# A change to a kernel

A Trainium2 kernel in raw Bass for eight cores. Each change is traced through the code before it is run; then its result is given, and at the end why.

## The inputs

From the reference program:

~~~python
kernel_name = 'mk_early_fusion_d1_tok_img2048_r4_c209aa'
~~~

The reference program's inputs, by name, type and shape, before any split over the cores:

~~~text
x: float32 [8, 192, 64, 2]
txt: float32 [8, 128, 512]
L0_tok_log_dt: float32 [192]
L0_tok_B_ri: float32 [192, 64, 2]
L0_tok_inv_A_real: float32 [192, 64]
L0_tok_A_imag: float32 [192, 64]
L0_attn_Wq: float32 [512, 512]
L0_attn_Wk: float32 [512, 128]
L0_attn_Wv: float32 [512, 128]
L0_attn_Wo: float32 [512, 512]
L0_ffn_w1: float32 [2048, 512]
L0_ffn_b1: float32 [2048]
L0_ffn_w2: float32 [512, 2048]
L0_ffn_b2: float32 [512]
~~~

## The kernel

This version passes the check below. Parts that the changes do not touch are left out, as marked.

~~~python
from contextlib import ExitStack
import numpy as np
import concourse.bass as bass
from concourse import mybir
from concourse.alu_op_type import AluOpType as ALU
ACT = mybir.ActivationFunctionType
AX = mybir.AxisListType
F32 = mybir.dt.float32
BF16 = mybir.dt.bfloat16
I32 = mybir.dt.int32
CORES = 8
P = 128
TOK, TXT, D = 192, 128, 512
SEQ = TOK + TXT
TILES = ((0, P), (P, P), (2 * P, SEQ - 2 * P))
NT = len(TILES)
NS = 64
HEADS, KV, DK = 32, 8, 16
GQ = HEADS // KV
PAIRS = DK // 2
INNER = 2048
KC = D // P
IC = INNER // P
STEP = 32
BLOCKS = D // STEP
HALF = STEP // 2
TAB = TOK // 2
GROUPS, PART = TOK // 64, 16
PARTS = 64 // PART
# ... lines 30 to 40 left out
def spread(ap, axis, n):
    ap = ap.unsqueeze(axis)
    shape = list(ap.shape)
    shape[axis] = n
    return ap.to_broadcast(shape)
class Chain:
    def __init__(self, engine, sem):
        self.engine, self.sem, self.k = engine, sem, 0
    def link(self, ins):
        self.k += 1
        ins.then_inc(self.sem, 1)
    def wait(self, step=None):
        self.engine.wait_ge(self.sem, self.k if step is None else step)
def make_consts():
# ... lines 55 to 57 left out
    cos, sin = (np.tile(f(ang).astype(np.float32).T, (P // PAIRS, 1)) for f in (np.cos, np.sin))
    rope = np.stack([cos, sin, sin, cos], axis=1)
    ident = np.eye(P, dtype=np.float32)
    i = np.arange(P)
    hidden = lambda row, col: np.where(col > row, np.float32(NEG), np.float32(0))
# ... lines 63 to 66 left out
    order = np.zeros((P, P), np.float32)
    order[i, i - i % STEP + np.where(i % STEP < HALF, HALF + i % STEP, STEP - 1 - i % STEP)] = 1.0
    lower = (i % (2 * DK) < DK)
    halves = np.stack([lower, ~lower], axis=1).astype(np.float32)
    masks = np.concatenate([ident, above, above64, below, below64, order, halves], axis=1)
    return np.ascontiguousarray(rope.astype(np.float32)), np.ascontiguousarray(masks.astype(np.float32))
MASKS = P + 2 * (P + 64)
ORDER = MASKS
HALVES = ORDER + P
CONSTS = HALVES + 2
def lay_out(x, txt, L0_tok_log_dt, L0_tok_B_ri, L0_tok_inv_A_real, L0_tok_A_imag, L0_attn_Wq, L0_attn_Wk, L0_attn_Wv, L0_attn_Wo,
            L0_ffn_w1, L0_ffn_b1, L0_ffn_w2, L0_ffn_b2):
    arr = lambda a: np.asarray(a, dtype=np.float32)
    by_parts = lambda a: arr(a).reshape(GROUPS, PARTS, PART, -1).transpose(1, 2, 0, 3).reshape(arr(a).shape)
    modes = lambda a: by_parts(a).reshape(2, TAB, NS).transpose(0, 2, 1).reshape(P, TAB)
    log_dt = np.repeat(by_parts(L0_tok_log_dt).reshape(2, 1, TAB), NS, axis=1).reshape(P, TAB)
    parts = lambda a: [modes(a[..., 0]), modes(a[..., 1])]
    shared = [log_dt, modes(L0_tok_inv_A_real), modes(L0_tok_A_imag)] + parts(arr(L0_tok_B_ri))
    split = lambda w: np.ascontiguousarray(arr(w).reshape(KC, P, -1, PAIRS, 2).transpose(1, 0, 4, 2, 3).reshape(P, KC, 2, -1))
# ... lines 86 to 93 stand in the diff
    }
    maps = []
    for core in range(CORES):
        own = {"ssm": np.ascontiguousarray(np.stack(shared + parts(arr(x)[core]), axis=1)), "txt": np.ascontiguousarray(arr(txt)[core])}
        maps.append({**same, **own})
    return maps
MAGNITUDE = 0x7FFFFFFF
def state_space(nc, env, ssm_in, X, heads):
    with ExitStack() as ctx:
        sb = lambda n, s, d=F32: ctx.enter_context(nc.sbuf_tensor(n, s, d))
        sem = lambda n: ctx.enter_context(nc.semaphore(n))
        consts = env["consts"]
        raw = sb("ssm_raw", [P, 7, TAB])
# ... lines 107 to 109 left out
        pairs = ("EX", "PM", "PX", "CB", "NM", "NX", "M", "G", "TRI", "RR", "FF", "AA", "EMX", "SHX", "TS", "PQ", "QX", "Q")
        small, wide = sb("ssm_small", [P, len(single), TAB]), sb("ssm_pairs", [P, len(pairs), 2, TAB])
        S = {n: small[:, j, :] for j, n in enumerate(single)} | {n: wide[:, j] for j, n in enumerate(pairs)}
        RA = S["EX"][:, 1, :]
        power = sb("ssm_power", [P, TAB], I32)
        turned = sb("ssm_turned", [P, 4, TAB])
        quarters = sb("ssm_quarters", [P, 2])
        turns, blocks = sb("ssm_turns", [P, TAB]), sb("ssm_block_turns", [P, TAB])
        NV, NW = HALF + 1, BLOCKS // 2 + 1
        CHV = (slice(0, HALF // 2 + 1), slice(HALF // 2 + 1, NV))
        fv, fw = sb("ssm_fv", [P, 2, NV, TAB]), sb("ssm_fw", [P, 3, NW, TAB])
        rv, rw = sb("ssm_rv", [P, NV, TAB]), sb("ssm_rw", [P, NW, TAB])
# ... lines 122 to 158 stand in the diff
            go = nc.scalar.activation
            plus, minus = quarters[:, 0:1], quarters[:, 1:2]
            act.wait_ge(s_raw, 16)
            go(S["EX"], raw[:, 0:2, :], ACT.Exp).then_inc(s_ex, 1)
            act.wait_ge(s_rate, 1)
            def magnitudes_v(steps):
                for e in steps:
                    a = HALF + e if e < HALF else STEP - 1 - e
                    go(magv[:, e, :], S["ARA"], ACT.Exp, scale=float(a)).then_inc(s_magv, 1)
            magnitudes_v(range(EARLY))
# ... lines 169 to 174 left out
            for j, c in enumerate(CHV):
                for k in range(c.start, c.stop):
                    go(fv[:, 1, k, :], turns[:, :], ACT.Copy, scale=float(k)).then_inc(s_xv, 1)
                act.wait_ge(s_xv, c.stop)
                go(rv[:, c, :], fv[:, 1, c, :], ACT.Copy, bias=ROUND).then_inc(s_rv, 1)
            act.wait_ge(s_blocks, 1)
            for k in range(NW):
                go(fw[:, 1, k, :], blocks[:, :], ACT.Copy, scale=float(k)).then_inc(s_xw, 1)
            act.wait_ge(s_xw, NW)
# ... lines 184 to 188 left out
            go(turned[:, 0::3, :], S["AA"], ACT.Sin, scale=-TWO_PI, bias=plus).then_inc(s_coefsin, 1)
            act.wait_ge(s_av, 2)
            go(fv[:, 0], fv[:, 0], ACT.Sin, scale=-TWO_PI, bias=plus).then_inc(s_sv, 1)
            go(fv[:, 1], fv[:, 1], ACT.Sin, scale=-TWO_PI).then_inc(s_sv, 1)
            act.wait_ge(s_aw, 1)
            go(fw[:, 2], fw[:, 0], ACT.Sin, scale=TWO_PI, bias=minus).then_inc(s_sw, 1)
            go(fw[:, 1], fw[:, 1], ACT.Sin, scale=-TWO_PI).then_inc(s_sw, 1)
            act.wait_ge(s_sw, 1)
            go(fw[:, 0], fw[:, 0], ACT.Sin, scale=-TWO_PI, bias=plus).then_inc(s_sw, 1)
            magnitudes_v(range(EARLY, STEP))
# ... lines 199 to 212 stand in the diff
            g = lambda x: S[x] if isinstance(x, str) else x
            def tt(o, a, b, op):
                ch.link(nc.vector.tensor_tensor(g(o), g(a), g(b), op))
                return ch.k
            def ts(o, a, s1, s2, op0, op1=None):
                ch.link(nc.vector.tensor_scalar(g(o), g(a), s1, s2, op0) if op1 is None else nc.vector.tensor_scalar(g(o), g(a), s1, s2, op0, op1))
                return ch.k
            def stt(o, a, s, b, op0, op1):
                ch.link(nc.vector.scalar_tensor_tensor(out=g(o), in0=g(a), scalar=s, in1=g(b), op0=op0, op1=op1))
# ... lines 222 to 224 left out
            def statistics(t):
                ch.link(nc.vector.bn_stats(stats[:, t, :], X[:, t, :]))
# ... lines 227 to 285 left out
            nc.vector.tensor_tensor(turns[:, :], S["T0"], S["K1"], ALU.subtract).then_inc(s_turns, 1)
# ... lines 287 to 303 left out
            nc.vector.tensor_tensor(blocks[:, :], S["K32"], S["R32"], ALU.subtract).then_inc(s_blocks, 1)
# ... lines 305 to 308 left out
            def wrap(f, r, done):
                nc.vector.scalar_tensor_tensor(out=f, in0=r, scalar=ROUND, in1=f, op0=ALU.subtract, op1=ALU.subtract).then_inc(done, 1)
            def size(to, f, done):
                nc.vector.tensor_scalar(to.bitcast(I32), f.bitcast(I32), MAGNITUDE, None, ALU.bitwise_and).then_inc(done, 1)
# ... lines 313 to 320 left out
            nc.vector.tensor_tensor(S["FF"], S["TRI"], S["RR"], ALU.subtract).then_inc(s_coefph, 1)
            dve.wait_ge(s_coefph, 1)
            size(S["AA"], S["FF"], s_coefph)
            for j, c in enumerate(CHV):
                dve.wait_ge(s_rv, j + 1)
                wrap(fv[:, 1, c, :], rv[:, c, :], s_wv)
                dve.wait_ge(s_wv, j + 1)
                size(fv[:, 0, c, :], fv[:, 1, c, :], s_av)
# ... lines 329 to 335 left out
            ch.wait()
            tt("EMX", turned[:, 0:2, :], two("EM"), ALU.mult)
            last = stt("SHX", turned[:, 2:4, :], 2.0, two("SH"), ALU.mult, ALU.mult)
            ch.wait(last)
            last = tt("TS", "EMX", "SHX", ALU.add)
            ch.wait(last)
            tt("PQ", "TS", two(S["G"][:, 0, :]), ALU.mult)
            last = tt("QX", "TS", two(S["G"][:, 1, :]), ALU.mult)
            ch.wait(last)
            tt(S["Q"][:, 0, :], S["PQ"][:, 0, :], S["QX"][:, 1, :], ALU.subtract)
            tt(S["Q"][:, 1, :], S["PQ"][:, 1, :], S["QX"][:, 0, :], ALU.add)
            near, far = slice(0, HALF), slice(HALF, STEP)
            COS, SIN = 0, 1
            for n in (COS, SIN):
                dve.wait_ge(s_sv, n + 1)
                dve.wait_ge(s_magv, HALF)
                nc.vector.tensor_tensor(V[:, n, near, :], fv[:, n, 0:HALF, :], magv[:, near, :], ALU.mult).then_inc(s_v, 1)
            flat = lambda a: a.rearrange("p s k h -> p (s k) h")
            by = lambda j: spread(S["Q"][:, j], 1, 2 * NW)
            dve.wait_ge(s_sw, 3)
            ch.wait()
            tt(flat(A[:, :, :, :]), flat(fw[:, 0:2]), by(0), ALU.mult)
            products = tt(flat(B[:, :, :, :]), flat(fw[:, 1:3]), by(1), ALU.mult)
            dve.wait_ge(s_magv, STEP)
            nc.vector.tensor_tensor(V[:, COS, far, :], fv[:, COS, 1:NV, :], magv[:, far, :], ALU.mult).then_inc(s_v, 1)
# ... lines 361 to 367 stand in the diff
                dve.wait_ge(s_magw, BLOCKS)
                ch.wait(last)
                nc.vector.scalar_tensor_tensor(out=W[:, SIN, up, h], in0=W[:, SIN, up, h], scalar=-1.0, in1=magw[:, up, h], op0=ALU.mult, op1=ALU.mult).then_inc(s_w, 1)
                nc.vector.tensor_tensor(W[:, COS, :, h], W[:, COS, :, h], magw[:, :, h], ALU.mult).then_inc(s_w, 1)
# ... lines 372 to 417 stand in the diff
        self.s_in = [sem(f"s_heads_in{u}") for u in range(3)]
# ... lines 419 to 430 stand in the diff
        self.swap = sb("heads_swap", [P, P])
        self.parts = sb("rope_parts", [P, 3, 2, 2, SEQ], BF16)
    def store_part(self, engine, u, part):
        rows = self.scratch[u][:, part * DK:(part + 1) * DK, :].rearrange("h (c e) t -> h c (e t)", e=2)
        engine.dma_start(rows, self.parts[0:self.rows[u], u, part].rearrange("p e t -> p (e t)")).then_inc(self.s_stored[u], 16)
    def load(self, engine, u):
        engine.wait_ge(self.s_stored[u], 32)
        dst = self.k if u == 0 else self.q[:, (u - 1) * 16:u * 16]
        rows = self.scratch[u].rearrange("h c t -> c h t")
        both, high = (dst[DK:3 * DK], dst[0:DK]) if u == 0 else (dst[0:2 * DK], dst[2 * DK:3 * DK])
        engine.dma_start(both, rows).then_inc(self.s_in[u], 16)
        engine.dma_start(high, rows[0:DK]).then_inc(self.s_in[u], 16)
def project(nc, env, heads, X, signs):
    with ExitStack() as ctx:
        sb = lambda n, s, d=F32: ctx.enter_context(nc.sbuf_tensor(n, s, d))
        sem = lambda n: ctx.enter_context(nc.semaphore(n))
        consts, rope = env["consts"], env["rope"]
        ident = consts[:, 0:P]
        Z, zT = sb("ln1_z", [P, NT, D]), sb("ln1_zt", [P, KC, SEQ])
# ... lines 450 to 452 left out
        products, rot = sb("rope_products", [P, 4, SEQ]), sb("rope_sums", [P, 2, 2, SEQ])
        parts = heads.parts
        psE = [ctx.enter_context(nc.psum_tensor(f"psE{i}", [P, 2, 512], F32)) for i in range(2)]
        psV = ctx.enter_context(nc.psum_tensor("psV", [P, NT, KV, DK], F32))
        s_ln, s_var, s_rstd, s_z, s_zt, s_zout = (sem(n) for n in ("s_ln1", "s_ln1_var", "s_ln1_rstd", "s_z", "s_z_turned", "s_z_out"))
        s_power, s_qk, s_v = (sem(n) for n in ("s_ln1_power", "s_qk", "s_v"))
        s_prod, s_rot, s_hi, s_lo = (sem(n) for n in ("s_rope_products", "s_rope_sums", "s_rope_hi", "s_rope_lo"))
        UNITS = ((KV * PAIRS, "wk", 0), (P, "wq", 0), (P, "wq", P))
        psT = [psE[k // 2][:, k % 2, 0:SEQ] for k in range(KC)]
        CLOCK = 8
        block = ctx.enter_context(nc.Block())
        @block.sync
# ... lines 465 to 471 stand in the diff
                    heads.store_part(sp, u, part)
                if u == 1:
                    heads.load(sp, 0)
                    heads.load(sp, 1)
            sp.wait_ge(heads.s_in[0], 32)
            sp.wait_ge(heads.s_in[1], 32)
        @block.vector
        def _(dve):
            ch = Chain(dve, s_ln)
            ch.link(nc.vector.bn_stats(stats[:, 1, :], X[:, 1, :]))
# ... lines 482 to 484 left out
            for t in range(NT):
                r = TILES[t][1]
                nc.vector.tensor_scalar(Z[0:r, t, :], X[0:r, t, :], mv[0:r, t, 0:1], rstd[0:r, t:t + 1], ALU.subtract, ALU.mult).then_inc(s_z, 1)
# ... lines 488 to 490 left out
            for u, (rows, _, _) in enumerate(UNITS):
                dve.wait_ge(s_qk, u + 1)
                dve.wait_ge(env["s_rope"], 16)
                if u == 0:
                    for j in range(4):
                        half = slice((j % 2) * rows, (j % 2 + 1) * rows)
                        nc.vector.tensor_tensor(products[0:rows, j, :], psE[0][half, 0, 0:SEQ], rope[half, j, :], ALU.mult).then_inc(s_prod, 1)
# ... lines 498 to 502 left out
                nc.vector.tensor_tensor(rot[0:rows, u % 2, 0, :], products[0:rows, 0, :], products[0:rows, 1, :], ALU.subtract).then_inc(s_rot, 1)
                nc.vector.tensor_tensor(rot[0:rows, u % 2, 1, :], products[0:rows, 2, :], products[0:rows, 3, :], ALU.add).then_inc(s_rot, 1)
                for eo in range(2):
                    dve.wait_ge(s_rot, 2 * u + eo + 1)
                    dve.wait_ge(s_hi, 2 * u + eo + 1)
                    nc.vector.tensor_tensor(parts[0:rows, u, 1, eo], rot[0:rows, u % 2, eo], parts[0:rows, u, 0, eo], ALU.subtract).then_inc(s_lo, 1)
        @block.gpsimd
        def _(pool):
# ... lines 511 to 518 left out
            for odd in range(2):
                ones = slice(DK * (1 - odd), DK * (1 - odd) + DK)
# ... lines 521 to 524 left out
        def _(act):
# ... lines 526 to 528 left out
            for k in (0, 2):
                act.wait_ge(s_zt, k + 1)
                nc.scalar.copy(zT[:, k, :], psT[k]).then_inc(s_zout, 1)
            for u, (rows, _, _) in enumerate(UNITS):
# ... lines 533 to 536 left out
                for eo in range(2):
                    act.wait_ge(s_rot, 2 * u + eo + 1)
                    nc.scalar.copy(parts[0:rows, u, 0, eo], rot[0:rows, u % 2, eo]).then_inc(s_hi, 1)
            nc.scalar.activation(warm[:, :], ident[:, 0:1], ACT.Exp)
            act.wait_ge(s_v, 1)
# ... lines 542 to 546 left out
        def _(pe):
# ... lines 548 to 550 left out
            for t, (t0, r) in enumerate(TILES):
                pe.wait_ge(s_z, t + 1)
                for k in range(KC):
                    mm = nc.tensor.transpose(psT[k][:, t0:t0 + r], Z[0:r, t, k * P:(k + 1) * P], ident[0:r, 0:r])
                    if t == NT - 1:
                        mm.then_inc(s_zt, 1)
            pe.wait_ge(s_zout, KC)
            for u, (rows, name, c0) in enumerate(UNITS):
                if u == 2:
                    pe.wait_ge(s_prod, 4)
                if u == 0:
                    for k in range(KC):
                        for eo in range(2):
                            mm = nc.tensor.matmul(psE[0][eo * rows:(eo + 1) * rows, 0, 0:SEQ], env[name][:, k, eo, :], zT[:, k, :],
                                                  start=(k == 0), stop=(k == KC - 1))
                else:
                    for eo in range(2):
                        for k in range(KC):
                            mm = nc.tensor.matmul(psE[u % 2][:, eo, 0:SEQ], env[name][:, k, eo, c0:c0 + P], zT[:, k, :],
                                                  start=(k == 0), stop=(k == KC - 1))
                mm.then_inc(s_qk, 1)
            for t, (t0, r, p0) in enumerate(((0, P, 0), (P, P, 0), (2 * P, 64, 0), (2 * P, 64, 64))):
                for k in range(KC):
                    mm = nc.tensor.matmul(psV[p0:p0 + r, min(t, 2)].rearrange("p g d -> p (g d)"), zT[:, k, t0:t0 + r], env["wv"][:, k, :],
                                          start=(k == 0), stop=(k == KC - 1))
            mm.then_inc(s_v, 1)
def project_heads(nc, env, k, done=None, tiles=range(NT)):
    for t in tiles:
        t0, r = TILES[t]
        for p0 in range(0, P, r):
            mm = nc.tensor.matmul(env["banks"][t][p0:p0 + r, :], env["att"][:, k, t0:t0 + r], env["wo"][:, k, :], start=(k == 0), stop=(k == KC - 1))
        if done is not None:
            mm.then_inc(done, 1)
def attention(nc, env, heads, X, signs):
    with ExitStack() as ctx:
        sb = lambda n, s, d=F32: ctx.enter_context(nc.sbuf_tensor(n, s, d))
        sem = lambda n: ctx.enter_context(nc.semaphore(n))
        consts, maskb, identb = env["consts"], env["maskb"], env["identb"]
# ... lines 589 to 591 left out
        R, RM = heads.ROWS, heads.ROWS + 2
# ... lines 593 to 604 left out
        s_use, s_free, s_split, s_mh = sem("s_small_bank_full"), sem("s_small_bank_free"), sem("s_split"), sem("s_max_parts")
        s_mrow, s_kk, s_exp, s_part = [sem(f"s_max_rows{i}") for i in range(KV)], sem("s_scores"), sem("s_exp"), sem("s_max_high")
        s_nd, s_odd, s_den, s_num, s_swap, s_rden, s_att = (
            sem(n) for n in ("s_weighted", "s_odd_part", "s_den", "s_num", "s_den_in_place", "s_rden", "s_att"))
        block = ctx.enter_context(nc.Block())
        UNITS, LATER = 5, SEQ - P
# ... lines 611 to 621 left out
                    tiles.append(("last", g // 2))
# ... lines 623 to 628 left out
        def _(sp):
            heads.load(sp, 2)
            for g in range(KV):
                sp.wait_ge(s_free, number[("turn", g)] + 1)
                rows = q[R:RM, GQ * g:GQ * g + GQ]
                sp.dma_start(rows[:, :, 0:2 * P], mT[:, g, :]).then_inc(s_mrow[g], 16)
                sp.dma_start(rows[:, :, 2 * P:SEQ].rearrange("r (u e) t -> r u e t", e=2), mT2[:, g, :].rearrange("p (e t) -> p e t", e=2)).then_inc(s_mrow[g], 16)
            b1_in, b2_in = env["bias_in"]
            sp.dma_start(env["b1"][:, :], b1_in.partition_broadcast(P)).then_inc(env["s_bias"], 16)
            sp.dma_start(env["b2"][:, :], b2_in.partition_broadcast(P)).then_inc(env["s_bias"], 16)
            for half in range(2):
                rows, c = slice(half * P // 2, (half + 1) * P // 2), half * INNER // 2
                sp.dma_start(env["b1_halves"][rows, :], b1_in[c:c + INNER // 2].partition_broadcast(P // 2)).then_inc(env["s_bias"], 16)
            for g in range(KV):
                sp.wait_ge(s_mrow[g], 32)
        @block.tensor
        def _(pe):
# ... lines 646 to 655 left out
            def maxima(g, unit):
# ... lines 657 to 659 left out
                if unit == 0:
                    for h in range(GQ):
                        nc.tensor.matmul(o[:, h * P:(h + 1) * P], qr[:, GQ * g + h, 0:P], k[:, g, 0:P], start=(h == 0), stop=False, skip_group_check=True)
                    mm = nc.tensor.matmul(o[:, :].rearrange("p (h k) -> p h k", h=GQ), identb[:, :], spread(hide, 1, GQ), start=False, stop=True, skip_group_check=True)
                elif unit < 3:
                    for h in range(2):
                        nc.tensor.matmul(o[:, h * 2 * P:(h + 1) * 2 * P], qr[:, head + h, P:2 * P], k[:, g, 0:2 * P], start=(h == 0), stop=False, skip_group_check=True)
                    mm = nc.tensor.matmul(o[:, :].rearrange("p (h k) -> p h k", h=2)[:, :, P:2 * P], identb[:, :], spread(hide, 1, 2), start=False, stop=True, skip_group_check=True)
                else:
                    nc.tensor.matmul(o[:, 2 * P:SEQ], identb[:, :], hide2, start=True, stop=False, skip_group_check=True)
                    for h in range(2):
                        mm = nc.tensor.matmul(o[64 * h:64 * h + 64, 0:SEQ], qr[:, head + h, 2 * P:SEQ], k[:, g, :], start=False, stop=(h == 1), skip_group_check=True)
                mm.then_inc(s_use, 1)
            def turn(g):
# ... lines 674 to 676 left out
                for t in range(2):
                    mm = nc.tensor.transpose(o[0:2 * GQ, t * P:(t + 1) * P], mh[:, g, t].rearrange("p r h -> p (r h)"), identb[:, :])
# ... lines 679 to 688 left out
            def last_scores(m):
                o = score_bank("last", m)[:, 0:256].rearrange("p (j t) -> p j t", j=4)
                nc.tensor.matmul(o, identb[:, :], spread(hideT2, 1, 4), start=True, stop=False, skip_group_check=True)
                for j in range(4):
                    for h in range(2):
                        head = 2 * GQ * m + 2 * j + h
                        mm = nc.tensor.matmul(o[64 * h:64 * h + 64, j, :], kk[:, head // GQ, 2 * P:SEQ], q[:, head, 2 * P:SEQ],
                                              start=False, stop=(j == 3), skip_group_check=True)
                mm.then_inc(s_kk, 1)
            def weighted(g):
# ... lines 699 to 703 left out
                for part in range(2):
                    c, cols = (slice(0, SEQ), slice(LATER, 512)) if part == 0 else (slice(P, SEQ), slice(0, LATER))
# ... lines 706 to 869 left out
class Signs:
    CHUNK = 1024
    RING = 8
    CHUNKS = 2 * D * INNER // (P * CHUNK)
    DURING_PROJECTION, BEFORE_LAYERS = (2, 1, 2), 14
    def __init__(self, nc, sb, sem, w1, w2):
        self.nc = nc
        self.w1, self.w2 = sb("w1_signs", [P, KC, INNER], BF16), sb("w2_signs", [P, IC, D], BF16)
        half = self.CHUNKS // 2
        self.stage, self.sizes = sb("w_stage", [P, self.RING, self.CHUNK]), sb("w_sizes", [P, 2, half])
        self.s_load = [sem(f"s_w_loaded{i}") for i in range(self.RING)]
        self.s_sign, self.s_size = sem("s_w_signs"), sem("s_w_sizes")
        flat = lambda w: w.rearrange("p k n -> p (k n)")
        columns = [slice(i * self.CHUNK, (i + 1) * self.CHUNK) for i in range(half)]
        self.sources = [flat(w)[:, c] for w in (w1, w2) for c in columns]
        self.places = [flat(w[:, :, :])[:, c] for w in (self.w1, self.w2) for c in columns]
# ... lines 886 to 894 left out
        w, half = self.stage[:, i % self.RING, :], self.CHUNKS // 2
# ... lines 896 to 898 left out
    def __init__(self, nc, sb, sem):
        self.nc, self.s_fill = nc, sem("s_numbers")
        self.root, self.invert, self.sum_eps = (sb("number_" + n, [P, NT]) for n in ("root", "invert", "sum_eps"))
        self.ones = sb("ones", [P, P])
    def fill(self, pool):
        for a, value in ((self.root, -0.5), (self.invert, -1.0), (self.sum_eps, self.RMS * INNER), (self.ones, 1.0)):
            self.nc.gpsimd.memset(a[:, :], value).then_inc(self.s_fill, 1)
def feed_forward(nc, env, signs, X, out):
# ... lines 907 to 918 left out
    HALF_ROWS = P // 2
    OUT_COLUMNS = [slice(0, D)] * (NT - 1) + [slice(0, D // 2)]
    with ExitStack() as ctx:
        sb = lambda n, s, d=F32: ctx.enter_context(nc.sbuf_tensor(n, s, d))
        sem = lambda n: ctx.enter_context(nc.semaphore(n))
        ident, b1, b2, mv, numbers = env["consts"][:, 0:P], env["b1"], env["b2"], env["ln_mv"], env["numbers"]
# ... lines 925 to 937 left out
        psY = [ctx.enter_context(nc.psum_tensor("psY", [P, 512], F32)), psH[2], psH[3]]
# ... lines 939 to 966 left out
        def _(dve):
# ... lines 968 to 1051 left out
            def turned(q):
                u = number["inner", 0, q]
                dve.wait_ge(s_turn, u + 1)
                nc.vector.tensor_scalar(gq[:, 0, KC * q:KC * q + KC, :], psG[u % RING], ROUND, None, ALU.subtract).then_inc(s_out[1], 1)
# ... lines 1056 to 1077 left out
        def _(pool):
            tt = nc.gpsimd.tensor_tensor
# ... lines 1080 to 1084 left out
            def limit(n, sc, size):
                of = lambda j: sc[:, j, n:n + 1]
                link(ts(of(PEAK), size[:, n:n + 1], TINY, 1.0 / numbers.LEVELS, ALU.max, ALU.mult))
                link(tt(of(INVERSE), of(PEAK), numbers.invert[:, 0:1], ALU.pow))
            def factor(n, sc, done):
                of = lambda j: sc[:, j, n:n + 1]
                ts(of(FACTOR), of(NORM), numbers.LEVELS / numbers.QUANT, of(INVERSE), ALU.mult, ALU.min).then_inc(done, 1)
            def step_size(n, sc, size, out_scale, layer, done):
                of = lambda j: sc[:, j, n:n + 1]
# ... lines 1094 to 1096 left out
                tt(out_scale[:, n:n + 1], of(STEP_SIZE), wm[:, layer:layer + 1], ALU.mult).then_inc(done, 1)
# ... lines 1098 to 1109 left out
            for n in range(NT - 1):
                tt(hb[:, n, :], X[:, n, :], b2[:, :], ALU.add).then_inc(s_hb, 1)
            for half in range(2):
                rows, c = slice(half * HALF_ROWS, (half + 1) * HALF_ROWS), slice(half * D // 2, (half + 1) * D // 2)
                pool.wait_ge(s_hb, NT - 1 + half)
                tt(hb[rows, NT - 1, 0:D // 2], X[rows, NT - 1, c], b2[rows, c], ALU.add).then_inc(s_hb, 1)
# ... lines 1116 to 1128 left out
        def _(act):
# ... lines 1130 to 1134 left out
            def minus_centered(n):
                act.wait_ge(s_mv, n + 1)
                nc.scalar.activation(z[:, n, :], X[:, n, :], ACT.Identity, bias=mv[:, n, 0:1], scale=-1.0).then_inc(s_minus, 1)
# ... lines 1138 to 1175 left out
        def _(pe):
# ... lines 1177 to 1184 left out
            def turn_in(n):
                pe.wait_ge(s_q1, n) if n else pe.wait_ge(s_q1v, 1)
                o = bank("in", n, 0)
                for k in range(KC):
                    mm = nc.tensor.transpose(o[:, k, :], z[:, n, k * P:(k + 1) * P], ident)
                mm.then_inc(s_turn, 1)
            def first_layer(n, q):
# ... lines 1192 to 1197 left out
                for k in range(KC):
                    if n < NT - 1:
                        mm = nc.tensor.matmul(o[:, :], xq[:, n, k, :], signs.w1[:, k, q * 512:(q + 1) * 512], start=(k == 0), stop=(k == KC - 1))
                    else:
                        for half in range(2):
                            rows, c = slice(half * HALF_ROWS, (half + 1) * HALF_ROWS), half * INNER // 2 + q * 512
                            mm = nc.tensor.matmul(o[rows, :], xq[:, n, k, rows], signs.w1[:, k, c:c + 512], start=(k == 0), stop=(k == KC - 1))
                mm.then_inc(s_f1, 1)
            def turn(n, q):
# ... lines 1207 to 1211 left out
                for c in range(KC):
                    mm = nc.tensor.transpose(o[:, c, :], g[:, n, (KC * q + c) * P:(KC * q + c + 1) * P], ident)
                mm.then_inc(s_turn, 1)
            def second_layer(n, q):
# ... lines 1216 to 1221 left out
                for c in range(KC * q, KC * q + KC):
                    if n < NT - 1:
                        mm = nc.tensor.matmul(psY[n][:, :], gq[:, n, c, :], signs.w2[:, c, :], start=(c == 0), stop=(c == last))
                    else:
                        for half in range(2):
                            for part in range(2):
                                rows, w = slice(part * HALF_ROWS, (part + 1) * HALF_ROWS), signs.w2[:, half * IC // 2 + c, part * D // 2:(part + 1) * D // 2]
                                mm = nc.tensor.matmul(psY[n][rows, 0:D // 2], gq[:, n, c, half * HALF_ROWS:(half + 1) * HALF_ROWS], w,
                                                      start=(c == 0 and half == 0), stop=(c == last and half == 1))
                if q == QUARTERS[n] - 1:
                    mm.then_inc(s_f2, 1)
            def weights_mean(layer):
                pe.wait_ge(s_total, layer + 1)
                nc.tensor.matmul(psY[0][:, layer:layer + 1], numbers.ones[:, :], total[:, layer:layer + 1], start=True, stop=True).then_inc(s_mean, 1)
# ... lines 1236 to 1240 left out
            keep_clock(CLOCK[1])
            for n in range(NT):
                for q in range(QUARTERS[n]):
                    first_layer(n, q)
                    if n == 1 and q == 0:
                        weights_mean(1)
                    if (n, q) in TURN_IN:
                        turn_in(TURN_IN.index((n, q)) + 1)
            for u, part in enumerate(INNER_PARTS):
# ... lines 1250 to 1256 stand in the diff
        X = sb("X", [P, NT, D])
        consts, rope = sb("consts", [P, CONSTS]), sb("rope", [P, 4, SEQ])
        env = {"consts": consts, "rope": rope, "identb": sb("identb", [P, P], BF16), "maskb": sb("maskb", [P, MASKS - P], BF16)}
        for name, w in (("wq", wq), ("wk", wk), ("wv", wv), ("wo", wo)):
            env[name] = sb("sb_" + name, list(w.shape))
        for name in ("s_consts", "s_txt", "s_attn_w", "s_rope"):
            env[name] = sem(name)
        env["ln_stats"], env["ln_mv"] = sb("ln_stats", [P, NT, 6]), sb("ln_mv", [P, NT, 2])
        env["numbers"] = Numbers(nc, sb, sem)
        def loads_early(sp):
            sp.dma_start(consts[:, :], consts_in).then_inc(env["s_consts"], 16)
        def loads_late(sp):
            sp.dma_start(X[TOK - P:P, 1, :], txt[0:2 * P - TOK, :]).then_inc(env["s_txt"], 16)
            for p0 in (0, P // 2):
                sp.dma_start(X[p0:p0 + SEQ - 2 * P, 2, :], txt[2 * P - TOK:TXT, :]).then_inc(env["s_txt"], 16)
            sp.dma_start(rope[:, :, :], rope_in).then_inc(env["s_rope"], 16)
            for name, w in (("wk", wk), ("wq", wq), ("wv", wv), ("wo", wo)):
# ... lines 1274 to 1280 stand in the diff
        env["att"] = sb("att", [P, KC, SEQ])
        env["banks"] = [ctx.enter_context(nc.psum_tensor(f"psP{i}", [P, 512], F32)) for i in range(NT)]
        env["s_bias"], env["s_wo"] = sem("s_bias"), sem("s_projected")
        env["bias_in"] = (b1, b2)
        with ExitStack() as of_heads:
            heads.more(lambda n, s, d=F32: of_heads.enter_context(nc.sbuf_tensor(n, s, d)))
# ... lines 1287 to 1293 stand in the diff
    maps = lay_out(**inputs)
    nc = _bacc.Bacc("TRN2", target_bir_lowering=False, num_devices=CORES)
    args = [nc.dram_tensor("in_" + n, maps[0][n].shape, F32, kind="ExternalInput").ap() for n in _NAMES]
    args.append(nc.dram_tensor("out", (SEQ, D), F32, kind="ExternalOutput").ap())
    build(nc, *args)
    shared = {n: a for n, a in maps[0].items()}
    r = _run(nc, [{"in_" + n: m[n] for n in _NAMES} for m in maps], core_ids=list(range(CORES)))
    return np.stack([r.results[core]["out"] for core in range(CORES)])
~~~

## The check

Each version is built for the chip and then run in the instruction-level simulator with its race detector on. The run must end, and the outputs must be finite and agree with the reference within bounds. A version can fail by a data race, a semaphore race, a deadlock, NaN or inf, wrong values, a read of memory that it has not written, or a refusal by the build. The simulator fills memory that was never written with NaN and refuses most reads of bytes that still belong to an earlier tile.

## Change 1, to the kernel above

~~~diff
--- before.py
+++ after.py
@@ -86,8 +86,10 @@
     blocks = lambda w, n: np.ascontiguousarray(arr(w).reshape(n, P, -1).transpose(1, 0, 2))
     by_groups = lambda w: arr(w).reshape(KC, 2, GQ, DK, D).transpose(0, 2, 1, 3, 4).reshape(D, D)
     rope, consts = make_consts()
+    padding = np.zeros((2, HEADS * SEQ // 2), np.float32)
+    padding[1] = np.full(HEADS * SEQ // 2, 0x3F803F80, np.uint32).view(np.float32)
     same = {
-        "rope": rope, "consts": consts, "wq": split(L0_attn_Wq), "wk": split(L0_attn_Wk),
+        "rope": rope, "consts": consts, "padding": padding, "wq": split(L0_attn_Wq), "wk": split(L0_attn_Wk),
         "wv": blocks(L0_attn_Wv, KC), "wo": blocks(by_groups(L0_attn_Wo), KC),
         "w1": blocks(arr(L0_ffn_w1).T, KC), "w2": blocks(arr(L0_ffn_w2).T, IC),
         "b1": np.ascontiguousarray(arr(L0_ffn_b1)), "b2": np.ascontiguousarray(arr(L0_ffn_b2)),
@@ -122,37 +124,42 @@
         magv, magw = sb("ssm_magv", [P, STEP, TAB]), sb("ssm_magw", [P, BLOCKS, TAB])
         V, W = sb("ssm_v", [P, 2, STEP, TAB]), sb("ssm_w", [P, 2, BLOCKS, TAB])
         A, B = sb("ssm_a", [P, 2, NW, TAB]), sb("ssm_b", [P, 2, NW, TAB])
-        KT = sb("ssm_kt", [GROUPS * STEP, 64, BLOCKS])
-        psK = [ctx.enter_context(nc.psum_tensor(f"psK{i}", [P, PART, BLOCKS], F32)) for i in range(PARTS)]
-        BANKS, of_bank = 4, BLOCKS // 4
-        psX = [ctx.enter_context(nc.psum_tensor(f"psXK{i}", [P, of_bank, GROUPS, STEP], F32)) for i in range(BANKS)]
+        IDX = 64
+        KT = sb("ssm_kt", [GROUPS * STEP, IDX, GROUPS, BLOCKS])
+        UNITS = ((0, 10), (10, 20), (20, 30), (30, 32))
+        psK = [[ctx.enter_context(nc.psum_tensor(f"psK{t}{b}", [P, 512], F32)) for b in range(len(UNITS))] for t in range(2)]
+        products = lambda t, b: psK[t][b][0:GROUPS * STEP, 0:(UNITS[b][1] - UNITS[b][0]) * GROUPS * BLOCKS].rearrange("p (r j c) -> p r j c", j=GROUPS, c=BLOCKS)
+        psX = [[psK[t][b][:, 0:BLOCKS // 2 * STEP].rearrange("p (c a) -> p c a", a=STEP) for t in range(2)] for b in range(2)]
         s_raw, s_coefs, s_quarter, s_dve = sem("s_ssm_rates_in"), sem("s_ssm_coefs_in"), sem("s_quarter"), sem("s_ssm_dve")
         s_ex, s_rate, s_arate, s_exp, s_turns, s_blocks = (sem(n) for n in ("s_decay", "s_rate", "s_log_decay", "s_small_exp", "s_turns", "s_block_turns"))
         s_magv, s_magw, s_xv, s_rv, s_wv, s_av, s_sv = (sem(n) for n in ("s_mag_v", "s_mag_w", "s_steps_v", "s_rounded_v", "s_wrapped_v", "s_abs_v", "s_sines_v"))
         s_xw, s_rw, s_ww, s_aw, s_sw = (sem(n) for n in ("s_steps_w", "s_rounded_w", "s_wrapped_w", "s_abs_w", "s_sines_w"))
         s_coefph, s_coefsin, s_v, s_w = sem("s_coef_phase"), sem("s_coef_sines"), sem("s_v_ready"), sem("s_w_ready")
         s_kmm, s_kact, s_kdve, s_kturn, s_kx = (sem(n) for n in ("s_k_ready", "s_k_copied_act", "s_k_copied_dve", "s_k_turned", "s_k_rows"))
-        W_UNITS = ((0, 16), (16, 27), (27, 32))
-        K_ORDER = (0, 2, 1, 3)
         CLOCK, EARLY = 2, 24
         sine_table = sb("sine_table", [P, 1])
+        BY_ACT = ((0, 0), (1, 0), (0, 1), (1, 1), (0, 2), (0, 3))
+        BY_DVE = ((1, 2), (1, 3))
         block = ctx.enter_context(nc.Block())
-        def tokens_out(b):
-            cols = slice(b * of_bank * STEP, (b + 1) * of_bank * STEP)
-            return [(X[p0:p0 + 64, t, cols].rearrange("p (c a) -> p c a", a=STEP), psX[b][0:64, :, j, :]) for j, (p0, t) in enumerate(((0, 0), (64, 0), (0, 1)))]
+        def rows_in(t, b):
+            r0, r1 = UNITS[b]
+            return KT[:, t * STEP + r0:t * STEP + r1], products(t, b)
+        def tokens_out(half, tile):
+            rows = P if tile == 0 else IDX
+            cols = slice(half * D // 2, (half + 1) * D // 2)
+            return X[0:rows, tile, cols].rearrange("p (c a) -> p c a", a=STEP), psX[half][tile][0:rows]
         @block.sync
         def _(sp):
             sp.dma_start(raw[:, 0:3, :], ssm_in[:, 0:3, :]).then_inc(s_raw, 16)
             sp.dma_start(raw[:, 3:7, :], ssm_in[:, 3:7, :]).then_inc(s_coefs, 16)
             env["loads_early"](sp)
             env["loads_late"](sp)
+            heads.fill(sp)
         @block.gpsimd
         def _(pool):
             nc.gpsimd.memset(quarters[:, 0:1], TWO_PI / 4).then_inc(s_quarter, 1)
             nc.gpsimd.memset(quarters[:, 1:2], -TWO_PI / 4).then_inc(s_quarter, 1)
             pool.wait_ge(s_quarter, 2)
-            pool.wait_ge(s_w, 3 * len(W_UNITS))
-            heads.fill(pool)
             env["numbers"].fill(pool)
         @block.scalar
         def _(act):
@@ -199,14 +206,13 @@
             for e in range(BLOCKS):
                 c = BLOCKS // 2 + e if e < BLOCKS // 2 else BLOCKS - 1 - e
                 go(magw[:, e, :], S["ARA"], ACT.Exp, scale=float(STEP * c)).then_inc(s_magw, 1)
-            for n in (0, 1, 2):
-                i = K_ORDER[n]
-                act.wait_ge(s_kmm, n + 1)
-                nc.scalar.copy(KT[:, i * PART:(i + 1) * PART, :], psK[i][0:GROUPS * STEP]).then_inc(s_kact, 1)
-            for b in (0, 1):
-                act.wait_ge(s_kturn, b + 1)
-                for dst, src in tokens_out(b):
-                    nc.scalar.copy(dst, src).then_inc(s_kx, 1)
+            for t, b in BY_ACT:
+                act.wait_ge(s_kmm, 2 * b + t + 1)
+                to, of = rows_in(t, b)
+                nc.scalar.copy(to, of).then_inc(s_kact, 1)
+            for half in range(2):
+                act.wait_ge(s_kturn, half + 1)
+                nc.scalar.copy(*tokens_out(half, 0)).then_inc(s_kx, 1)
         @block.vector
         def _(dve):
             ch = Chain(dve, s_dve)
@@ -361,7 +367,7 @@
             nc.vector.scalar_tensor_tensor(out=V[:, SIN, far, :], in0=fv[:, SIN, 1:NV, :], scalar=-1.0, in1=magv[:, far, :], op0=ALU.mult, op1=ALU.mult).then_inc(s_v, 1)
             up, down = slice(0, BLOCKS // 2), slice(BLOCKS // 2, BLOCKS)
             ch.wait(products)
-            for r0, r1 in W_UNITS:
+            for r0, r1 in UNITS:
                 h = slice(r0 * GROUPS, r1 * GROUPS)
                 tt(W[:, :, up, h], A[:, :, 0:NW - 1, h], B[:, :, 0:NW - 1, h], ALU.subtract)
                 last = tt(W[:, :, down, h], A[:, :, 1:NW, h], B[:, :, 1:NW, h], ALU.add)
@@ -372,46 +378,46 @@
                 nc.vector.tensor_tensor(W[:, SIN, down, h], W[:, SIN, down, h], magw[:, down, h], ALU.mult).then_inc(s_w, 1)
             dve.wait_ge(env["s_txt"], 48)
             statistics(2)
-            dve.wait_ge(s_kmm, PARTS)
-            i = K_ORDER[PARTS - 1]
-            nc.vector.tensor_copy(KT[:, i * PART:(i + 1) * PART, :], psK[i][0:GROUPS * STEP]).then_inc(s_kdve, 1)
-            for b in (2, 3):
-                dve.wait_ge(s_kturn, b + 1)
-                for dst, src in tokens_out(b):
-                    nc.vector.tensor_copy(dst, src).then_inc(s_kx, 1)
-            dve.wait_ge(s_kx, BANKS * GROUPS)
+            for t, b in BY_DVE:
+                dve.wait_ge(s_kmm, 2 * b + t + 1)
+                to, of = rows_in(t, b)
+                nc.vector.tensor_copy(to, of).then_inc(s_kdve, 1)
+            for half in range(2):
+                dve.wait_ge(s_kturn, half + 1)
+                nc.vector.tensor_copy(*tokens_out(half, 1)).then_inc(s_kx, 1)
+            dve.wait_ge(s_kx, 4)
             statistics(0)
         @block.tensor
         def _(pe):
             pe.wait_ge(s_v, 4)
-            for n, (r0, r1) in enumerate(W_UNITS):
-                pe.wait_ge(s_w, 3 * (n + 1))
-                for row in range(r0, r1):
-                    half, r = divmod(row, PART)
+            for b, (r0, r1) in enumerate(UNITS):
+                pe.wait_ge(s_w, 3 * (b + 1))
+                for r in range(r0, r1):
+                    h = slice(r * GROUPS, (r + 1) * GROUPS)
                     for part in range(2):
-                        for j in range(GROUPS):
-                            for t in range(2):
-                                h, rows = row * GROUPS + j, slice(t * NS, (t + 1) * NS)
-                                mm = nc.tensor.matmul(psK[2 * t + half][j * STEP:(j + 1) * STEP, r, :], V[rows, part, :, h], W[rows, part, :, h],
-                                                      start=(part == 0), stop=(part == 1))
-                                if r == PART - 1 and part == 1 and j == GROUPS - 1:
-                                    mm.then_inc(s_kmm, 1)
+                        for t in range(2):
+                            rows = slice(t * NS, (t + 1) * NS)
+                            mm = nc.tensor.matmul(products(t, b)[:, r - r0], V[rows, part, :, h].rearrange("p e j -> p j e"),
+                                                  W[rows, part, :, h].rearrange("p c j -> p j c"), start=(part == 0), stop=(part == 1))
+                            if r == r1 - 1 and part == 1:
+                                mm.then_inc(s_kmm, 1)
             pe.wait_ge(env["s_consts"], 16)
-            pe.wait_ge(s_kact, PARTS - 1)
-            pe.wait_ge(s_kdve, 1)
-            rows = slice(0, GROUPS * STEP)
-            for c in range(BLOCKS):
-                e = c - BLOCKS // 2 if c >= BLOCKS // 2 else BLOCKS - 1 - c
-                mm = nc.tensor.transpose(psX[c // of_bank][0:64, c % of_bank].rearrange("p j a -> p (j a)"), KT[rows, :, e],
-                                         consts[rows, ORDER:ORDER + GROUPS * STEP])
-                if c % of_bank == of_bank - 1:
-                    mm.then_inc(s_kturn, 1)
+            pe.wait_ge(s_kact, len(BY_ACT))
+            pe.wait_ge(s_kdve, len(BY_DVE))
+            for half in range(2):
+                for c in range(half * BLOCKS // 2, (half + 1) * BLOCKS // 2):
+                    e = c - BLOCKS // 2 if c >= BLOCKS // 2 else BLOCKS - 1 - c
+                    for j in range(GROUPS):
+                        rows, (tile, p0) = slice(j * STEP, (j + 1) * STEP), divmod(j * IDX, P)
+                        mm = nc.tensor.matmul(psX[half][tile][p0:p0 + IDX, c % (BLOCKS // 2), :], KT[rows, :, j, e],
+                                              consts[rows, ORDER + j * STEP:ORDER + (j + 1) * STEP], start=True, stop=True)
+                mm.then_inc(s_kturn, 1)
             for _ in range(CLOCK):
-                nc.tensor.matmul(psK[0].rearrange("p r c -> p (r c)"), consts[:, 0:P], consts[:, 0:PART * BLOCKS], start=True, stop=True)
+                nc.tensor.matmul(psK[0][3][:, 0:256], consts[:, 0:P], consts[:, 0:256], start=True, stop=True)
 class Heads:
     ROWS = 3 * DK
-    def __init__(self, nc, sb, sem, k_rows, q_rows):
-        self.nc = nc
+    def __init__(self, nc, sb, sem, k_rows, q_rows, padding):
+        self.nc, self.padding = nc, padding
         self.q = sb("heads_q", [P, HEADS, SEQ], BF16)
         self.k = sb("heads_k", [P, KV, SEQ], BF16)
         self.s_fill = sem("s_heads_filled")
@@ -419,12 +425,12 @@
         self.s_stored = [sem(f"s_parts_stored{u}") for u in range(3)]
         self.rows = (KV * PAIRS, P, P)
         self.scratch = [k_rows, q_rows[0:HEADS // 2], q_rows[HEADS // 2:HEADS]]
-    def fill(self, pool):
-        fills = ((self.k[32:64, :, :], 1.0), (self.k[64:P, :, :].bitcast(F32), 0.0),
-                 (self.q[32:64, :, :].bitcast(F32), 0.0), (self.q[64:P, :, :].bitcast(F32), 0.0))
-        for n, (rows, value) in enumerate(fills):
-            self.nc.gpsimd.memset(rows, value).then_inc(self.s_fill, 1)
-            pool.wait_ge(self.s_fill, n + 1)
+    def fill(self, engine):
+        zeros, ones = self.padding[0:1, :], self.padding[1:2, 0:KV * SEQ // 2]
+        fills = ((self.k[32:64, :, :], ones), (self.k[64:P, :, :], zeros[:, 0:KV * SEQ // 2]), (self.q[32:P, :, :], zeros))
+        for rows, of in fills:
+            flat = rows.rearrange("p h t -> p (h t)").bitcast(F32)
+            engine.dma_start(flat, of[0, :].partition_broadcast(flat.shape[0])).then_inc(self.s_fill, 16)
     def more(self, sb):
         self.v = sb("heads_v", [P, 2, KV, 2 * DK])
         self.v_last = sb("heads_v_last", [P, KV, 2 * DK])
@@ -465,7 +471,7 @@
         def _(sp):
             for i in range(signs.RING):
                 signs.load(sp, i)
-            sp.wait_ge(heads.s_fill, 4)
+            sp.wait_ge(heads.s_fill, 48)
             for u in range(len(UNITS)):
                 for part in range(2):
                     sp.wait_ge(s_lo if part else s_hi, 2 * u + 2)
@@ -1250,7 +1256,7 @@
                 for ahead in INNER_PARTS[AHEAD[u - 1] if u else 0:AHEAD[u]]:
                     turn(*ahead)
                 second_layer(*part)
-def build(nc, ssm, txt, rope_in, consts_in, wq, wk, wv, wo, w1, w2, b1, b2, out):
+def build(nc, ssm, txt, rope_in, consts_in, padding, wq, wk, wv, wo, w1, w2, b1, b2, out):
     with ExitStack() as ctx:
         sb = lambda n, s, d=F32: ctx.enter_context(nc.sbuf_tensor(n, s, d))
         sem = lambda n: ctx.enter_context(nc.semaphore(n))
@@ -1274,7 +1280,7 @@
                 dst = env[name]
                 sp.dma_start(dst if len(w.shape) != len(dst.shape) else dst[tuple(slice(None) for _ in w.shape)], w).then_inc(env["s_attn_w"], 16)
         env["loads_early"], env["loads_late"] = loads_early, loads_late
-        heads = Heads(nc, sb, sem, nc.dram_tensor("k_rows", (KV, 2 * DK, SEQ), BF16).ap(), nc.dram_tensor("q_rows", (HEADS, 2 * DK, SEQ), BF16).ap())
+        heads = Heads(nc, sb, sem, nc.dram_tensor("k_rows", (KV, 2 * DK, SEQ), BF16).ap(), nc.dram_tensor("q_rows", (HEADS, 2 * DK, SEQ), BF16).ap(), padding)
         state_space(nc, env, ssm, X, heads)
         signs = Signs(nc, sb, sem, w1, w2)
         env["b1"], env["b2"], env["b1_halves"] = sb("b1_rows", [P, INNER]), sb("b2_rows", [P, D]), sb("b1_halves", [P, INNER // 2])
@@ -1287,7 +1293,7 @@
             project(nc, env, heads, X, signs)
             attention(nc, env, heads, X, signs)
         feed_forward(nc, env, signs, X, out)
-_NAMES = ("ssm", "txt", "rope", "consts", "wq", "wk", "wv", "wo", "w1", "w2", "b1", "b2")
+_NAMES = ("ssm", "txt", "rope", "consts", "padding", "wq", "wk", "wv", "wo", "w1", "w2", "b1", "b2")
 def kernel(**inputs):
     import concourse.bacc as _bacc
     from concourse.bass_utils import run_bass_kernel_spmd as _run
~~~

### Trace

1. The hunks in order.
 - `lay_out`: new DRAM input `padding`, shape (2, 5120) fp32.
 - `state_space` buffers: `KT` becomes [96, 64, 3, 16], `psK` becomes 2 x 4 tensors [P, 512], `psX` becomes views of `psK`; `UNITS` has four entries, and `BY_ACT`/`BY_DVE` are new.
 - `sync`/`gpsimd`: `heads.fill` moves from the pool to DMAs on SP, and the pool's wait on `s_w` goes.
 - Scalar tail: six copies into `KT`, two into `X`.
 - Vector: loop over `UNITS`, two `KT` copies, two `X` copies, `s_kx` target 4.
 - Tensor: matmuls 96 x 48, then matmuls by `ORDER` blocks instead of transposes.
 - `Heads`: argument `padding` and the new `fill`.
 - `project`: `s_fill` target 48.
 - `build`, `_NAMES`: the new argument.

2. Padding. HEADS*SEQ//2 = 32*320/2 = 5120 words. Row 1 holds 0x3F803F80, which is two bf16 ones and a finite fp32. `_NAMES` puts "padding" fifth, and `build(nc, ssm, txt, rope_in, consts_in, padding, ...)` takes it fifth. The dictionary `same` supplies it to every core. The binding agrees.

3. Fill shapes. `self.k[32:64]` flattens to 8*320 = 2560 bf16, hence 1280 fp32; `ones` is `[1:2, 0:1280]`. `self.k[64:P]` takes 1280 zeros on 64 partitions. `self.q[32:P]` flattens to 10240 bf16 = 5120 fp32, with 5120 zeros on 96 partitions. Both sides are fp32, so SP's queue performs no cast. The bytes equal the old memsets: ones in k rows 32-63, zeros elsewhere.

4. Can a fill land after a head load into the same rows, for example q rows 32-47? Three DMAs add 16 each, and `sp.wait_ge(heads.s_fill, 48)` is the complete total, so no partial count of one DMA can stand in for another. `store_part` and `load` follow that wait on the same SP sequencer. The Trainium skill's DMA page requires a full completion count, not queue order, and 48 is that count. The order is closed.

5. The removed pool wait. `pool.wait_ge(s_w, 3 * len(W_UNITS))` preceded the memsets of q, k and the numbers. The q and k memsets are gone. `env["numbers"].fill(pool)` writes `root`, `invert`, `sum_eps` and `ones`, allocated in `build` before `state_space` and read by no printed line of that block. Nothing needs the older delay.

6. SBUF space. `KT` grows from 64*16*4 = 4096 to 64*3*16*4 = 12288 bytes, so 8192 more. Outside tensors: X 6144, consts 2568, rope 5120, identb and maskb 1024, wq and wo 16384, wk and wv 4096, q 20480, k 5120, about 700 small: roughly 61.6 KB. In the block: raw 2688, pairs 13824, turned/power/turns/blocks 2688, fv 13056, fw 10368, rv 6528, rw 3456, magv 12288, magw 6144, V 24576, W 12288, A and B 13824, KT 12288: 134016. Together about 195.7 KB of about 212,800 bytes usable, plus `small` at 384 bytes per name. The names are left out; about 45 would be needed to overflow. The exact total cannot be formed, so a small risk remains.

7. PSUM space. Eight tensors of 512 fp32 are eight whole banks. `banks`, `psE` and `psV` are created after `state_space` has closed its stack. It fits exactly.

8. Product matmuls. For r=0, b=0: `h` = 0:3; stationary `V[rows, part, :, h]` as [64, 3, 32] is 96 columns, moving W as [64, 3, 16] is 48, and the output `products(t,0)[:, 0]` is [96, 3, 16]. r=9 ends at column 480; r=15 sits in b=1 at columns 240-287; r=31 is b=3, r-r0=1, columns 48-95. All are below 512. The stationary operand now has two free dimensions (strides 1 and 96); an ISA pattern carries such steps, and no page refuses it.

9. Does a `start` destroy an open group? Per bank the sequence is part 0 with start, then part 1 with stop, for one r; t=0 and t=1 use different tensors. The next r's start clears bits but not data, by the Trainium skill's PSUM page, and the earlier r is complete. Row tiles 0 and 64 therefore never share a bank in this phase.

10. Counts. `s_kmm` rises at (b,t) to 2b+t+1. ACT waits 1,2,3,4,5,7; DVE waits 6 and 8. These match `2 * b + t + 1`, and each copied bank is finished and left alone by PE. `s_w` gets three increments per unit, 12 in all; PE waits 3,6,9,12, and unit 3 covers h 90:96, the columns used by r=30,31.

11. Name collision: the vector body assigns `products = tt(...)`. That is local to `_(dve)`; `rows_in` resolves `products` in `state_space`, where it remains the lambda. It closes.

12. KT contents. The old index was i*16+r with i=2t+half, hence t*32+row. The new slice `t * STEP + r0` gives the same index. Off-diagonal (j, j') blocks are extra finite values; the reader takes `KT[rows, :, j, e]` with rows j*32 to j*32+31, which is the diagonal. BY_ACT and BY_DVE together cover all eight (t,b), so all 64 indices are written, and PE waits `s_kact` 6 and `s_kdve` 2.

13. Order matmuls. Each gives [64 x 32] = KT block transposed times the 32-block of `order`, which is block diagonal by its own definition. j=0,1,2 go to (tile 0, p0 0), (0, 64), (1, 0): the same X places as before. c=0, 8 and 15 write slots 0, 0 and 7 of their half, and X columns half*256 + slot*32. The permutation matches.

14. Can row tiles collide in one bank? j=0 uses row tile 0 into quadrants 0-1 and j=1 row tile 32 into quadrants 2-3 of the same bank; j=2 uses row tile 64 into another bank. AWS's guide, as quoted by the skill, speaks of the whole bank for row tiles; the measured collision was for one bank x quadrant. The quadrants here are disjoint, with different column tiles, so the measured condition is not met, though this is the least comfortable access.

15. PE reuse against readers. Half 0 overwrites `psK[0][0]` and `psK[1][0]`, half 1 `psK[0][1]` and `psK[1][1]`, all after both copy waits. While PE writes half 1, ACT and DVE read half 0's two different banks. The clock matmuls use `psK[0][3]`, whose reader (0,3) is in `s_kact` 6. No two engines meet in a bank.

16. X and the ends. ACT writes X[0:128, 0], DVE X[0:64, 1]; the text DMA fills X[64:128, 1]. `s_kx` totals 2+2 = 4, the target. `s_kturn` rises on the last matmul of each half, and matmuls complete in program order. PE, ACT and DVE form no cycle, since each wait names earlier work.

17. Forecast: no fault was found. The riskiest new accesses are PE's writes into reused banks, closed by `pe.wait_ge(s_kact, len(BY_ACT))` and `pe.wait_ge(s_kdve, len(BY_DVE))`. The residue is the row-tile bank question, the three-dimensional stationary operand and the unseen length of `single`. A pass is expected.

Verdict before the run: it passes the check (chance of passing: 83 in 100).

### Result

The version was refused by the build.

~~~text
AssertionError: matmul: the stationary operand (lhsT) lowers to [[6144, 64], [1, 3], [96, 32]], which must be a [K, M] pattern with exactly one free dimension (got 3 dims including the partition dim); slice or rearrange lhsT so its free dims merge (the compiler back end: "RHS AP can only have one free dimension")
  line 1304, in kernel: build(nc, *args)
  line 1284, in build: state_space(nc, env, ssm, X, heads)
  line 390, in state_space: @block.tensor
  line 400, in _: mm = nc.tensor.matmul(products(t, b)[:, r - r0], V[rows, part, :, h].rearrange("p e j -> p j e"),
~~~

## Why change 1 failed

Another version passed the same check. Against the failing version:

~~~diff
--- before.py
+++ after.py
@@ -77,7 +77,7 @@
 def lay_out(x, txt, L0_tok_log_dt, L0_tok_B_ri, L0_tok_inv_A_real, L0_tok_A_imag, L0_attn_Wq, L0_attn_Wk, L0_attn_Wv, L0_attn_Wo,
             L0_ffn_w1, L0_ffn_b1, L0_ffn_w2, L0_ffn_b2):
     arr = lambda a: np.asarray(a, dtype=np.float32)
-    by_parts = lambda a: arr(a).reshape(GROUPS, PARTS, PART, -1).transpose(1, 2, 0, 3).reshape(arr(a).shape)
+    by_parts = lambda a: arr(a).reshape(GROUPS, 2, STEP, -1).transpose(1, 0, 2, 3).reshape(arr(a).shape)
     modes = lambda a: by_parts(a).reshape(2, TAB, NS).transpose(0, 2, 1).reshape(P, TAB)
     log_dt = np.repeat(by_parts(L0_tok_log_dt).reshape(2, 1, TAB), NS, axis=1).reshape(P, TAB)
     parts = lambda a: [modes(a[..., 0]), modes(a[..., 1])]
@@ -122,7 +122,7 @@
         fv, fw = sb("ssm_fv", [P, 2, NV, TAB]), sb("ssm_fw", [P, 3, NW, TAB])
         rv, rw = sb("ssm_rv", [P, NV, TAB]), sb("ssm_rw", [P, NW, TAB])
         magv, magw = sb("ssm_magv", [P, STEP, TAB]), sb("ssm_magw", [P, BLOCKS, TAB])
-        V, W = sb("ssm_v", [P, 2, STEP, TAB]), sb("ssm_w", [P, 2, BLOCKS, TAB])
+        V, W = sb("ssm_v", [P, 2, GROUPS, STEP, STEP]), sb("ssm_w", [P, 2, BLOCKS, TAB])
         A, B = sb("ssm_a", [P, 2, NW, TAB]), sb("ssm_b", [P, 2, NW, TAB])
         IDX = 64
         KT = sb("ssm_kt", [GROUPS * STEP, IDX, GROUPS, BLOCKS])
@@ -351,11 +351,13 @@
             tt(S["Q"][:, 0, :], S["PQ"][:, 0, :], S["QX"][:, 1, :], ALU.subtract)
             tt(S["Q"][:, 1, :], S["PQ"][:, 1, :], S["QX"][:, 0, :], ALU.add)
             near, far = slice(0, HALF), slice(HALF, STEP)
+            table = lambda n, e: V[:, n, :, e, :].rearrange("p j e r -> p e j r")
+            by_group = lambda a: a.rearrange("p e (j r) -> p e j r", j=GROUPS)
             COS, SIN = 0, 1
             for n in (COS, SIN):
                 dve.wait_ge(s_sv, n + 1)
                 dve.wait_ge(s_magv, HALF)
-                nc.vector.tensor_tensor(V[:, n, near, :], fv[:, n, 0:HALF, :], magv[:, near, :], ALU.mult).then_inc(s_v, 1)
+                nc.vector.tensor_tensor(table(n, near), by_group(fv[:, n, 0:HALF, :]), by_group(magv[:, near, :]), ALU.mult).then_inc(s_v, 1)
             flat = lambda a: a.rearrange("p s k h -> p (s k) h")
             by = lambda j: spread(S["Q"][:, j], 1, 2 * NW)
             dve.wait_ge(s_sw, 3)
@@ -363,19 +365,22 @@
             tt(flat(A[:, :, :, :]), flat(fw[:, 0:2]), by(0), ALU.mult)
             products = tt(flat(B[:, :, :, :]), flat(fw[:, 1:3]), by(1), ALU.mult)
             dve.wait_ge(s_magv, STEP)
-            nc.vector.tensor_tensor(V[:, COS, far, :], fv[:, COS, 1:NV, :], magv[:, far, :], ALU.mult).then_inc(s_v, 1)
-            nc.vector.scalar_tensor_tensor(out=V[:, SIN, far, :], in0=fv[:, SIN, 1:NV, :], scalar=-1.0, in1=magv[:, far, :], op0=ALU.mult, op1=ALU.mult).then_inc(s_v, 1)
+            nc.vector.tensor_tensor(table(COS, far), by_group(fv[:, COS, 1:NV, :]), by_group(magv[:, far, :]), ALU.mult).then_inc(s_v, 1)
+            for j in range(GROUPS):
+                nc.vector.scalar_tensor_tensor(out=table(SIN, far)[:, :, j], in0=by_group(fv[:, SIN, 1:NV, :])[:, :, j], scalar=-1.0,
+                                               in1=by_group(magv[:, far, :])[:, :, j], op0=ALU.mult, op1=ALU.mult).then_inc(s_v, 1)
             up, down = slice(0, BLOCKS // 2), slice(BLOCKS // 2, BLOCKS)
             ch.wait(products)
             for r0, r1 in UNITS:
-                h = slice(r0 * GROUPS, r1 * GROUPS)
-                tt(W[:, :, up, h], A[:, :, 0:NW - 1, h], B[:, :, 0:NW - 1, h], ALU.subtract)
-                last = tt(W[:, :, down, h], A[:, :, 1:NW, h], B[:, :, 1:NW, h], ALU.add)
+                pairs_at = lambda a, c: a[:, :, c, :].rearrange("p s c (j r) -> p s (c j) r", j=GROUPS)[:, :, :, r0:r1]
+                at = lambda a: a.rearrange("p c (j r) -> p (c j) r", j=GROUPS)[:, :, r0:r1]
+                tt(pairs_at(W, up), pairs_at(A, slice(0, NW - 1)), pairs_at(B, slice(0, NW - 1)), ALU.subtract)
+                last = tt(pairs_at(W, down), pairs_at(A, slice(1, NW)), pairs_at(B, slice(1, NW)), ALU.add)
                 dve.wait_ge(s_magw, BLOCKS)
                 ch.wait(last)
-                nc.vector.scalar_tensor_tensor(out=W[:, SIN, up, h], in0=W[:, SIN, up, h], scalar=-1.0, in1=magw[:, up, h], op0=ALU.mult, op1=ALU.mult).then_inc(s_w, 1)
-                nc.vector.tensor_tensor(W[:, COS, :, h], W[:, COS, :, h], magw[:, :, h], ALU.mult).then_inc(s_w, 1)
-                nc.vector.tensor_tensor(W[:, SIN, down, h], W[:, SIN, down, h], magw[:, down, h], ALU.mult).then_inc(s_w, 1)
+                nc.vector.scalar_tensor_tensor(out=at(W[:, SIN, up]), in0=at(W[:, SIN, up]), scalar=-1.0, in1=at(magw[:, up]), op0=ALU.mult, op1=ALU.mult).then_inc(s_w, 1)
+                nc.vector.tensor_tensor(at(W[:, COS]), at(W[:, COS]), at(magw[:, :]), ALU.mult).then_inc(s_w, 1)
+                nc.vector.tensor_tensor(at(W[:, SIN, down]), at(W[:, SIN, down]), at(magw[:, down]), ALU.mult).then_inc(s_w, 1)
             dve.wait_ge(env["s_txt"], 48)
             statistics(2)
             for t, b in BY_DVE:
@@ -389,16 +394,15 @@
             statistics(0)
         @block.tensor
         def _(pe):
-            pe.wait_ge(s_v, 4)
+            pe.wait_ge(s_v, 3 + GROUPS)
             for b, (r0, r1) in enumerate(UNITS):
                 pe.wait_ge(s_w, 3 * (b + 1))
                 for r in range(r0, r1):
-                    h = slice(r * GROUPS, (r + 1) * GROUPS)
                     for part in range(2):
                         for t in range(2):
                             rows = slice(t * NS, (t + 1) * NS)
-                            mm = nc.tensor.matmul(products(t, b)[:, r - r0], V[rows, part, :, h].rearrange("p e j -> p j e"),
-                                                  W[rows, part, :, h].rearrange("p c j -> p j c"), start=(part == 0), stop=(part == 1))
+                            mm = nc.tensor.matmul(products(t, b)[:, r - r0], V[rows, part, :, :, r].rearrange("p j e -> p (j e)"),
+                                                  W[rows, part, :, r::STEP].rearrange("p c j -> p j c"), start=(part == 0), stop=(part == 1))
                             if r == r1 - 1 and part == 1:
                                 mm.then_inc(s_kmm, 1)
             pe.wait_ge(env["s_consts"], 16)
~~~

The build stops at the first product matmul. Its stationary operand is `V[rows, part, :, h].rearrange("p e j -> p j e")`, with `V` shaped [P, 2, STEP, TAB] and `h` three neighbouring columns. One partition row holds 2*32*96 = 6144 elements. `j` therefore steps 1 with count 3 and `e` steps TAB = 96 with count 32: exactly the message's `[[6144, 64], [1, 3], [96, 32]]`. The two free dimensions merge only if the outer step equals the inner step times its count: with `j` outside, 96*32 is not 1, and with `e` outside 1*3 would still not be 96. The deciding rule comes from the message: lhsT must be a [K, M] pattern with one free dimension. The kernel before the change took `V[rows, part, :, h]` with a single integer `h`, so its only free dimension was [96, 32].

The repair lays `V` out as [P, 2, GROUPS, STEP, STEP]. `V[rows, part, :, :, r]` then has `j` at step 1024 and `e` at step 32 with count 32. Since 32*32 = 1024, `"p j e -> p (j e)"` merges to [32, 96]. That cures the operand. The group-major column order this needs is carried through by `by_parts`, `table`, `by_group`, `pairs_at`, `at` and `r::STEP`, and PE's first wait becomes `3 + GROUPS`, for the six `s_v` increments.

On a chip. The build refuses this version, so no program exists and nothing reaches a chip.

The trace in hindsight. Step 8 went wrong. It found the operand and its two strides, then closed with "an ISA pattern carries such steps, and no page refuses it", so legality was taken from the absence of a rule. What a general operand can encode was assumed to hold for the stationary operand of a matmul. The printed code gave the strides and the contrast: every other stationary operand printed in full, such as `zT[:, k, t0:t0 + r]` or `KT[rows, :, j, e]`, has one free dimension, while some moving operands, such as `spread(hide, 1, GQ)`, have two. Setting 96*32 against 1 shows that no merge is possible. Step 17 lists the operand only as residue and still forecasts a pass.

The row-tile question of step 14 was left as residue; the order matmuls it concerns appear in no hunk of the repair, and the version that passed has them unchanged. The simulator pass settles nothing about that point on a chip.

To carry over. When a change batches matmuls by widening the stationary operand, write its [step, count] pairs and check that the free dimensions merge into one; the moving operand is not evidence, since it may keep two.
